# Software pipelining of the projection phase: the next block's normalisation and row transposes are started inside the current block, with the x loads and weight fold reordered to suit

A Trainium2 kernel in raw Bass, reviewed for correctness before it was run.

## The reference

~~~python
import numpy as np
import jax
import jax.numpy as jnp
def _softmax(x, axis=-1):
    return jax.nn.softmax(x, axis=axis)
def _gelu(x):
    return jax.nn.gelu(x, approximate=True)
def _silu(x):
    return jax.nn.silu(x)
def _sigmoid(x):
    return jax.nn.sigmoid(x)
def _layernorm(x, axis=-1, eps=1e-05):
    m = jnp.mean(x, axis=axis, keepdims=True)
    v = jnp.var(x, axis=axis, keepdims=True)
    return (x - m) / jnp.sqrt(v + eps)
def _scatter_add(tgt, idx, src, axis=0):
    return tgt.at[idx].add(src)
def _segment_sum(src, seg, n):
    return jax.ops.segment_sum(src, seg, n)
kernel_name = 'mk_seq_preln_d1_jaxref_r4_5abbea'
def setup_inputs(seed: int=0):
    np.random.seed(seed)
    _w = jnp.asarray
    def _L0_attn_setup():
        import jax, jax.numpy as jnp
        import numpy as np
        import math
        B, T, C = (2, 512, 256)
        H, L = (16, 64)
        DH = C // H
        DHE = DH // 2
        THETA = 10000.0
        def _rope_cache(t, dim):
            inv_freq = 1.0 / THETA ** (jnp.arange(0, dim, 2, dtype=jnp.float32) / dim)
            freqs = jnp.arange(t, dtype=jnp.float32)[:, None] * inv_freq[None, :]
            emb = jnp.concatenate((freqs, freqs), axis=-1)
            return (jnp.cos(emb), jnp.sin(emb))
        def _apply_rope(x, cos, sin):
            x1 = x[..., 0::2]
            x2 = x[..., 1::2]
            rot = jnp.stack((-x2, x1), axis=-1).reshape(x.shape)
            return x * cos[None, None] + rot * sin[None, None]
        key = jax.random.key(seed)
        ks = jax.random.split(key, 10)
        s = 0.02
        return {'x': jax.random.normal(ks[0], (B, T, C), jnp.float32), 'Wq_down': jax.random.normal(ks[1], (C, H * L), jnp.float32) * s, 'Wk_down': jax.random.normal(ks[2], (C, H * L), jnp.float32) * s, 'Wv_down': jax.random.normal(ks[3], (C, H * L), jnp.float32) * s, 'Wq_up_c': jax.random.normal(ks[4], (L, DHE), jnp.float32) * s, 'Wq_up_e': jax.random.normal(ks[5], (L, DHE), jnp.float32) * s, 'Wk_up_c': jax.random.normal(ks[6], (L, DHE), jnp.float32) * s, 'Wk_up_e': jax.random.normal(ks[7], (L, DHE), jnp.float32) * s, 'Wv_up': jax.random.normal(ks[8], (L, DH), jnp.float32) * s, 'Wc': jax.random.normal(ks[9], (C, C), jnp.float32) * s}
    _L0_attn_in = _L0_attn_setup()
    def _L0_ffn_setup():
        import jax, jax.numpy as jnp
        import numpy as np
        HIDDEN = 256
        NUM_EXPERTS = 8
        TOP_K = 2
        B, S = (4, 256)
        key = jax.random.key(seed)
        ks = jax.random.split(key, 8)
        H, E = (HIDDEN, NUM_EXPERTS)
        sc = lambda fan_in: 1.0 / np.sqrt(fan_in)
        x = jax.random.normal(ks[0], (B, S, H), dtype=jnp.float32)
        Wr = jax.random.uniform(ks[1], (H, E), minval=-sc(H), maxval=sc(H), dtype=jnp.float32)
        br = jax.random.uniform(ks[2], (E,), minval=-sc(H), maxval=sc(H), dtype=jnp.float32)
        W1 = jax.random.uniform(ks[3], (E, H, 2 * H), minval=-sc(H), maxval=sc(H), dtype=jnp.float32)
        b1 = jax.random.uniform(ks[4], (E, 2 * H), minval=-sc(H), maxval=sc(H), dtype=jnp.float32)
        W2 = jax.random.uniform(ks[5], (E, 2 * H, H), minval=-sc(2 * H), maxval=sc(2 * H), dtype=jnp.float32)
        b2 = jax.random.uniform(ks[6], (E, H), minval=-sc(2 * H), maxval=sc(2 * H), dtype=jnp.float32)
        return {'x': x, 'Wr': Wr, 'br': br, 'W1': W1, 'b1': b1, 'W2': W2, 'b2': b2}
    _L0_ffn_in = _L0_ffn_setup()
    _d = {'L0_attn_x': _L0_attn_in['x'], 'L0_attn_Wq_down': _L0_attn_in['Wq_down'], 'L0_attn_Wk_down': _L0_attn_in['Wk_down'], 'L0_attn_Wv_down': _L0_attn_in['Wv_down'], 'L0_attn_Wq_up_c': _L0_attn_in['Wq_up_c'], 'L0_attn_Wq_up_e': _L0_attn_in['Wq_up_e'], 'L0_attn_Wk_up_c': _L0_attn_in['Wk_up_c'], 'L0_attn_Wk_up_e': _L0_attn_in['Wk_up_e'], 'L0_attn_Wv_up': _L0_attn_in['Wv_up'], 'L0_attn_Wc': _L0_attn_in['Wc'], 'L0_ffn_Wr': _L0_ffn_in['Wr'], 'L0_ffn_br': _L0_ffn_in['br'], 'L0_ffn_W1': _L0_ffn_in['W1'], 'L0_ffn_b1': _L0_ffn_in['b1'], 'L0_ffn_W2': _L0_ffn_in['W2'], 'L0_ffn_b2': _L0_ffn_in['b2']}
    _x0 = _d['L0_attn_x']
    _d['L0_attn_x'] = jax.random.normal(jax.random.fold_in(jax.random.key(seed), 1), (4, 2048, 256), dtype=_x0.dtype)
    del _x0
    return _d
def reference(L0_attn_x, L0_attn_Wq_down, L0_attn_Wk_down, L0_attn_Wv_down, L0_attn_Wq_up_c, L0_attn_Wq_up_e, L0_attn_Wk_up_c, L0_attn_Wk_up_e, L0_attn_Wv_up, L0_attn_Wc, L0_ffn_Wr, L0_ffn_br, L0_ffn_W1, L0_ffn_b1, L0_ffn_W2, L0_ffn_b2):
    def _L0_attn_ref(x, Wq_down, Wk_down, Wv_down, Wq_up_c, Wq_up_e, Wk_up_c, Wk_up_e, Wv_up, Wc):
        import jax, jax.numpy as jnp
        import numpy as np
        import math
        B, T, C = (2, 512, 256)
        H, L = (16, 64)
        DH = C // H
        DHE = DH // 2
        THETA = 10000.0
        def _rope_cache(t, dim):
            inv_freq = 1.0 / THETA ** (jnp.arange(0, dim, 2, dtype=jnp.float32) / dim)
            freqs = jnp.arange(t, dtype=jnp.float32)[:, None] * inv_freq[None, :]
            emb = jnp.concatenate((freqs, freqs), axis=-1)
            return (jnp.cos(emb), jnp.sin(emb))
        def _apply_rope(x, cos, sin):
            x1 = x[..., 0::2]
            x2 = x[..., 1::2]
            rot = jnp.stack((-x2, x1), axis=-1).reshape(x.shape)
            return x * cos[None, None] + rot * sin[None, None]
        b, t, c = x.shape
        q_lat = (x @ Wq_down).reshape(b, t, H, L)
        k_lat = (x @ Wk_down).reshape(b, t, H, L)
        v_lat = (x @ Wv_down).reshape(b, t, H, L)
        q_c = jnp.einsum('bthl,ld->bhtd', q_lat, Wq_up_c)
        q_e = jnp.einsum('bthl,ld->bhtd', q_lat, Wq_up_e)
        k_c = jnp.einsum('bthl,ld->bhtd', k_lat, Wk_up_c)
        k_e = jnp.einsum('bthl,ld->bhtd', k_lat, Wk_up_e)
        v = jnp.einsum('bthl,ld->bhtd', v_lat, Wv_up)
        cos, sin = _rope_cache(t, DHE)
        q = jnp.concatenate([q_c, _apply_rope(q_e, cos, sin)], axis=-1)
        k = jnp.concatenate([k_c, _apply_rope(k_e, cos, sin)], axis=-1)
        scale = 1.0 / math.sqrt(DH)
        scores = jnp.einsum('bhqd,bhkd->bhqk', q, k) * scale
        causal = jnp.tril(jnp.ones((t, t), dtype=bool))
        scores = jnp.where(causal[None, None], scores, -jnp.inf)
        att = jax.nn.softmax(scores, axis=-1)
        y = jnp.einsum('bhqk,bhkd->bhqd', att, v)
        y = y.transpose(0, 2, 1, 3).reshape(b, t, c)
        return y @ Wc
    def _L0_ffn_ref(x, Wr, br, W1, b1, W2, b2):
        import jax, jax.numpy as jnp
        import numpy as np
        HIDDEN = 256
        NUM_EXPERTS = 8
        TOP_K = 2
        B, S = (4, 256)
        B_, S_, H = x.shape
        xf = x.reshape(-1, H)
        logits = xf @ Wr + br
        topk_w, topk_idx = jax.lax.top_k(logits, TOP_K)
        topk_w = jax.nn.softmax(topk_w, axis=-1)
        gate = jnp.sum(jax.nn.one_hot(topk_idx, NUM_EXPERTS, dtype=xf.dtype) * topk_w[..., None], axis=1)
        h = jax.nn.relu(jnp.einsum('th,ehf->etf', xf, W1) + b1[:, None, :])
        y = jnp.einsum('etf,efh->eth', h, W2) + b2[:, None, :]
        out = jnp.einsum('te,eth->th', gate, y)
        return out.reshape(B_, S_, H)
    x = L0_attn_x
    x = x + _L0_attn_ref(_layernorm(x, axis=-1), L0_attn_Wq_down, L0_attn_Wk_down, L0_attn_Wv_down, L0_attn_Wq_up_c, L0_attn_Wq_up_e, L0_attn_Wk_up_c, L0_attn_Wk_up_e, L0_attn_Wv_up, L0_attn_Wc)
    x = x + _L0_ffn_ref(_layernorm(x, axis=-1), L0_ffn_Wr, L0_ffn_br, L0_ffn_W1, L0_ffn_b1, L0_ffn_W2, L0_ffn_b2)
    return x
_drawn_inputs = setup_inputs
def setup_inputs(seed=0):
    import zlib
    import numpy as np
    out = dict(_drawn_inputs(seed))
    spreads = {}
    factors = {'L0_attn_Wq_down': 8.0,
     'L0_attn_Wk_down': 8.0,
     'L0_attn_Wv_down': 8.0,
     'L0_attn_Wq_up_c': 8.0,
     'L0_attn_Wq_up_e': 8.0,
     'L0_attn_Wk_up_c': 8.0,
     'L0_attn_Wk_up_e': 8.0,
     'L0_attn_Wv_up': 8.0,
     'L0_attn_Wc': 8.0,
     'L0_ffn_b1': 39.026,
     'L0_ffn_b2': 21.235,
     'L0_ffn_br': 8.0,
     'L0_ffn_W1': 2.785}
    for name, (base, spread) in spreads.items():
        noise = np.random.default_rng([zlib.crc32(name.encode()), seed]).standard_normal(out[name].shape)
        drawn = base * np.exp(spread * noise) if base else spread * noise
        out[name] = jnp.asarray(drawn.astype(out[name].dtype))
    for name, factor in factors.items():
        out[name] = (out[name] * factor).astype(out[name].dtype)
    return out
~~~

## The kernel before

This version passed the check below.

Parts that the change does not touch are left out, as marked.

~~~python
from contextlib import ExitStack
import concourse.bass as bass
from concourse import mybir
P = 128
B, T, C = 4, 2048, 256
H, L, DH = 16, 64, 16
DHE = DH // 2
E, F = 8, 512
EPS = 1e-5
TB = 512
TILES = TB // P
CH = T // TB
NB = B * CH
QT = T // P
CC = C // P
HP = H // 2
GH = 4
HG = H // GH
NG = B * HG
VW = DH + 1
PARTS = 3
PRIMED = 1
ALU = mybir.AluOpType
ACT = mybir.ActivationFunctionType
AX = mybir.AxisListType
# ... lines 26 to 29 left out
RSQRT_MAGIC = float(0x5F3759DF)
class Steps:
    def __init__(self, engine, sem, base=0):
        self.engine, self.sem, self.base, self.n = engine, sem, base, 0
    def done(self, instruction):
        instruction.then_inc(self.sem, 1)
        self.n += 1
        self.engine.wait_ge(self.sem, self.base + self.n)
def layer_norm_stats(nc, steps, x, stats, mv, var, rstd, tmp, alone):
    for j in range(TILES):
        last = nc.vector.bn_stats(stats[:, j, :], x[:, j, :])
# ... lines 41 to 56 left out
LN_STEPS = 5 + 9
def three_products(nc, out, stationary, moving, first, last):
    (s_hi, s_lo), (m_hi, m_lo) = stationary, moving
    nc.tensor.matmul(out, s_lo, m_hi, start=first, stop=False, skip_group_check=True)
    nc.tensor.matmul(out, s_hi, m_lo, start=False, stop=False, skip_group_check=True)
    return nc.tensor.matmul(out, s_hi, m_hi, start=False, stop=last, skip_group_check=True)
def make_identity(nc, eng, ident, sem):
    nc.gpsimd.memset(ident[:, :], 0.0).then_inc(sem, 1)
    eng.wait_ge(sem, 1)
    nc.gpsimd.affine_select(out=ident[:, :], in_=ident[:, :], compare_op=ALU.not_equal, fill=1.0, base=0,
                            pattern=[[-1, P]], channel_multiplier=1).then_inc(sem, 1)
def project(nc, x, downs, ups, rope_cos, rope_sin, parts_dram, v_dram):
    NDOWN = 3
    with ExitStack() as ctx:
        def sb(name, shape, dt):
            return ctx.enter_context(nc.sbuf_tensor(name, shape, dt))
        def sem(name):
            return ctx.enter_context(nc.semaphore(name))
        def bank(name):
            return ctx.enter_context(nc.psum_tensor(name, [P, 512], F32))
# ... lines 77 to 95 left out
        swapped = sb("swapped", [P, 2, TB], F32)
        turned = sb("turned", [P, 2, TB], F32)
        rest = sb("rest", [P, 4, TB], F32)
        parts = sb("parts", [P, 2, 4, PARTS, TB], BF16)
        v_out = sb("v_out", [P, 2, HG, TILES, GH, VW], F32)
        ps_t = [bank(f"ps_t{i}") for i in range(CC)]
        ps_p = [bank(f"ps_p{i}") for i in range(4)]
        ps_v = [bank(f"ps_v{i}") for i in range(2)]
        ident_made = sem("ident_made")
        up_clear = sem("up_clear")
        ups_in = sem("ups_in")
        downs_in = sem("downs_in")
        rope_in = sem("rope_in")
        down_turned = sem("down_turned")
        down_copied = sem("down_copied")
        folded = sem("folded")
        w_hi_made = sem("w_hi_made")
        w_made = sem("w_made")
        ones_set = sem("ones_set")
        x_in = [sem(f"x_in{u}") for u in range(2)]
        dve_step = sem("dve_step1")
        dve_alone = sem("dve_alone1")
        pool_alone = sem("pool_alone1")
        xn_made = sem("xn_made1")
        xt_turned = sem("xt_turned1")
        xt_hi_made = sem("xt_hi_made1")
        xt_lo_made = sem("xt_lo_made1")
        projected = sem("projected")
        v_projected = sem("v_projected")
        raw_copied = sem("raw_copied")
        part1_made = sem("part1_made")
        plain_rest = sem("plain_rest")
        part2_made = sem("part2_made")
        part3_made = sem("part3_made")
        swap_made = sem("swap_made")
        sine_made = sem("sine_made")
        raw_read = sem("raw_read")
        turned_made = sem("turned_made")
        v_copied = sem("v_copied")
        parts_out = [sem(f"parts_out{u}") for u in range(2)]
        v_stored = [sem(f"v_stored{u}") for u in range(2)]
        x_v = x.rearrange("b (c j p) d -> (b c) p j d", p=P, j=TILES)
        PROJ = [(0, 0), (1, 0), (0, 1), (1, 1)]
        block = ctx.enter_context(nc.Block())
        @block.sync
        def _(sp):
            for u in range(2):
                sp.sem_inc(parts_out[u], 16 * PRIMED)
                sp.sem_inc(v_stored[u], 16 * PRIMED)
            for m in range(NDOWN):
                sp.dma_start(down[:, m, :, :], downs[m].rearrange("(a p) n -> p a n", p=P)).then_inc(downs_in, 16)
            sp.wait_ge(up_clear, 2)
            for m, halves in enumerate(ups):
                for half, w in enumerate(halves):
                    for h2 in range(2):
                        rows = slice(h2 * L, (h2 + 1) * L)
                        to = up[rows, m, half, h2, :] if m < 2 else up_v[rows, h2, :]
                        sp.dma_start(to, w).then_inc(ups_in, 16)
            def load_x(n, u):
                sp.dma_start(xin[:, u, :, :], x_v[n, :, :, :]).then_inc(x_in[u], 16)
            def store(n, u):
                sp.wait_ge(part3_made, 4 * n + 4 + PRIMED)
                for i, (t, half) in enumerate(PROJ):
                    to = parts_dram[t, :, half, :, :, bass.ds(n * TB, TB)]
                    sp.dma_start(to.rearrange("s j h n -> (j h) s n"),
                                 parts[:, u, i, :, :]).then_inc(parts_out[u], 16)
                sp.wait_ge(v_copied, 2 * n + 2 + PRIMED)
                sp.dma_start(v_dram[:, :, bass.ds(n * TILES, TILES), :, :].rearrange("a p j h d -> p a (j h d)"),
                             v_out[:, u, :, :, :, :].rearrange("p a j h d -> p a (j h d)")).then_inc(v_stored[u], 16)
            for u in range(2):
                load_x(u, u)
            with sp.Fori(0, NB // 2 - 1) as k:
                for u in range(2):
                    store(2 * k + u, u)
                    sp.wait_ge(xn_made, 2 * k + u + 1)
                    load_x(2 * k + 2 + u, u)
            for u in range(2):
                store(NB - 2 + u, u)
            for u in range(2):
                sp.wait_ge(parts_out[u], NB // 2 * 4 * 16 + 16 * PRIMED)
                sp.wait_ge(v_stored[u], NB // 2 * 16 + 16 * PRIMED)
        @block.gpsimd
        def _(pool):
            pool.sem_inc(part3_made, PRIMED)
            nc.gpsimd.memset(up[:, :, :, :, :], 0.0).then_inc(up_clear, 1)
            nc.gpsimd.memset(up_v[:, :, :], 0.0).then_inc(up_clear, 1)
            make_identity(nc, pool, ident, ident_made)
            nc.gpsimd.memset(v_out[:, :, :, :, :, :], 1.0).then_inc(ones_set, 1)
            for table, src in ((cos, rope_cos), (sin, rope_sin)):
                pool.dma_start(table[:, :], src).then_inc(rope_in, 16)
            pool.wait_ge(rope_in, 2 * 16)
            with pool.Fori(0, B) as b:
                with pool.Fori(0, CH // 2) as c2:
                    for u in range(2):
                        n = (b * (CH // 2) + c2) * 2 + u
                        for i in range(2):
                            pool.wait_ge(swap_made, 2 * n + i + 1)
                            pool.sem_inc(pool_alone, 1)
                            nc.gpsimd.tensor_tensor(out=swapped[:, i, :], in0=swapped[:, i, :],
                                                    in1=sin[:, bass.ds((c2 * 2 + u) * TB, TB)],
                                                    op=ALU.mult).then_inc(sine_made, 1)
                        for i in range(4):
                            pool.wait_ge(part2_made, 4 * n + i + 1)
                            if i == 0:
                                pool.wait_ge(parts_out[u], (b * (CH // 2) + c2) * (4 * 16) + 16 * PRIMED)
                            nc.gpsimd.tensor_tensor(out=parts[:, u, i, 2, :], in0=rest[:, i, :],
                                                    in1=parts[:, u, i, 1, :],
                                                    op=ALU.subtract).then_inc(part3_made, 1)
        @block.scalar
        def _(act):
            act.sem_inc(raw_copied, PRIMED)
            act.sem_inc(v_copied, PRIMED)
            for g in range(NDOWN * 4):
                act.wait_ge(down_turned, g + 1)
                nc.scalar.copy(down_t[:, g // 4, 2 * (g % 4):2 * (g % 4) + 2, :].rearrange("p a n -> p (a n)"),
                               ps_p[g % 4][:, :]).then_inc(down_copied, 1)
            for m in range(NDOWN):
                act.wait_ge(folded, m + 1)
                nc.scalar.copy(w_hi[:, m, :, :].rearrange("p a n -> p (a n)"), ps_p[m][:, :]).then_inc(w_hi_made, 1)
            act.wait_ge(ones_set, 1)
            with act.Fori(0, NB // 2) as k:
                for u in range(2):
                    n = 2 * k + u
                    for a in range(CC):
                        act.wait_ge(xt_turned, CC * n + a + 1 + PRIMED)
                        nc.scalar.copy(xt_hi[:, u, a, :], ps_t[a][:, :]).then_inc(xt_hi_made, 1)
                    act.wait_ge(parts_out[u], k * (4 * 16) + 16 * PRIMED)
                    act.wait_ge(v_stored[u], k * 16 + 16 * PRIMED)
                    for i in range(2):
                        act.wait_ge(projected, 4 * n + i + 1)
                        nc.scalar.copy(parts[:, u, i, 0, :], ps_p[i][:, :]).then_inc(part1_made, 1)
                    act.wait_ge(raw_read, 2 * n + PRIMED)
                    for i in range(2):
                        act.wait_ge(projected, 4 * n + i + 3)
                        nc.scalar.copy(raw[:, i, :], ps_p[2 + i][:, :]).then_inc(raw_copied, 1)
                    for j in range(2):
                        act.wait_ge(v_projected, 2 * n + j + 1)
                        for s in range(2):
                            last = nc.scalar.copy(
                                v_out[:, u, :, 2 * j + s, :, 0:DH],
                                ps_v[j][:, s * C:(s + 1) * C].rearrange("p (a h d) -> p a h d", a=HG, h=GH))
                        last.then_inc(v_copied, 1)
                    for i in range(2):
                        act.wait_ge(turned_made, 2 * n + i + 1)
                        nc.scalar.copy(parts[:, u, 2 + i, 0, :], turned[:, i, :]).then_inc(part1_made, 1)
        @block.vector
        def _(dve):
            for s in (raw_read, plain_rest, xt_lo_made):
                dve.sem_inc(s, PRIMED)
            for m in range(NDOWN):
                dve.wait_ge(w_hi_made, m + 1)
                nc.vector.tensor_tensor(out=w_lo[:, m, :, :].rearrange("p a n -> p (a n)"), in0=ps_p[m][:, :],
                                        in1=w_hi[:, m, :, :].bitcast(F32).rearrange("p a n -> p (a n)"),
                                        op=ALU.subtract).then_inc(w_made, 1)
            dve.wait_ge(rope_in, 2 * 16)
            STEPS = LN_STEPS + 2
            with dve.Fori(0, B) as b:
                with dve.Fori(0, CH // 2) as c2:
                    for u in range(2):
                        k = b * (CH // 2) + c2
                        n = 2 * k + u
                        steps = Steps(dve, dve_step, n * STEPS)
                        dve.wait_ge(x_in[u], 16 * k + 16)
                        layer_norm_stats(nc, steps, xin[:, u, :, :], stats, mv, var, rstd, tmp, dve_alone)
                        dve.wait_ge(xt_turned, CC * n + PRIMED)
                        for j in range(TILES):
                            last = nc.vector.tensor_scalar(xn[:, u, j, :], xin[:, u, j, :], mv[:, j, 0:1],
                                                           rstd[:, j:j + 1], ALU.subtract, ALU.mult)
                        last.then_inc(xn_made, 1)
                        for a in range(CC):
                            dve.wait_ge(xt_hi_made, CC * n + a + 1)
                            nc.vector.tensor_tensor(out=xt_lo[:, u, a, :], in0=ps_t[a][:, :],
                                                    in1=xt_hi[:, u, a, :].bitcast(F32),
                                                    op=ALU.subtract).then_inc(xt_lo_made, 1)
                        dve.wait_ge(part3_made, 4 * n + PRIMED)
                        for i in range(2):
                            dve.wait_ge(part1_made, 4 * n + i + 1)
                            last = nc.vector.tensor_tensor(out=rest[:, i, :], in0=ps_p[i][:, :],
                                                           in1=parts[:, u, i, 0, :], op=ALU.subtract)
                            last.then_inc(plain_rest, 1)
                            dve.wait_ge(plain_rest, 2 * n + i + 1 + PRIMED)
                            nc.vector.tensor_copy(parts[:, u, i, 1, :], rest[:, i, :]).then_inc(part2_made, 1)
                        for i in range(2):
                            dve.wait_ge(raw_copied, 2 * n + i + 1 + PRIMED)
                            dve.sem_inc(dve_alone, 1)
                            nc.vector.stream_shuffle(swapped[:, i, :], raw[:, i, :],
                                                     [j ^ H for j in range(32)]).then_inc(swap_made, 1)
                            nc.vector.tensor_tensor(out=turned[:, i, :], in0=raw[:, i, :],
                                                    in1=cos[:, bass.ds((c2 * 2 + u) * TB, TB)],
                                                    op=ALU.mult).then_inc(raw_read, 1)
                        for i in range(2):
                            dve.wait_ge(raw_read, 2 * n + i + 1 + PRIMED)
                            dve.wait_ge(sine_made, 2 * n + i + 1)
                            nc.vector.tensor_tensor(out=turned[:, i, :], in0=turned[:, i, :],
                                                    in1=swapped[:, i, :], op=ALU.add).then_inc(turned_made, 1)
                        for i in range(2):
                            dve.wait_ge(part1_made, 4 * n + i + 3)
                            steps.done(nc.vector.tensor_tensor(out=rest[:, 2 + i, :], in0=turned[:, i, :],
                                                               in1=parts[:, u, 2 + i, 0, :], op=ALU.subtract))
                            nc.vector.tensor_copy(parts[:, u, 2 + i, 1, :],
                                                  rest[:, 2 + i, :]).then_inc(part2_made, 1)
                        assert steps.n == STEPS
        @block.tensor
        def _(pe):
            pe.sem_inc(xt_turned, PRIMED)
            pe.wait_ge(ident_made, 2)
            pe.wait_ge(downs_in, NDOWN * 16)
            for g in range(NDOWN * 4):
                if g >= 4:
                    pe.wait_ge(down_copied, g - 3)
                for s in range(2):
                    pair = 2 * (g % 4) + s
                    for a in range(CC):
                        at = s * C + a * P
                        last = nc.tensor.transpose(ps_p[g % 4][:, at:at + P],
                                                   down[:, g // 4, a, pair * P:(pair + 1) * P], ident[:, :])
                last.then_inc(down_turned, 1)
            pe.wait_ge(down_copied, NDOWN * 4)
            pe.wait_ge(ups_in, 5 * 2 * 16)
            for m in range(NDOWN):
                for a in range(CC):
                    for pair in range(HP):
                        to = ps_p[m][:, a * C:(a + 1) * C]
# ... lines 319 to 327 left out
                last.then_inc(folded, 1)
            pe.wait_ge(w_made, NDOWN)
            with pe.Fori(0, NB // 2) as k:
                for u in range(2):
                    n = 2 * k + u
                    pe.wait_ge(xn_made, n + 1)
                    pe.wait_ge(xt_lo_made, CC * n + PRIMED)
                    for a in range(CC):
                        for j in range(TILES):
                            last = nc.tensor.transpose(ps_t[a][:, j * P:(j + 1) * P],
                                                       xn[:, u, j, a * P:(a + 1) * P], ident[:, :])
                        last.then_inc(xt_turned, 1)
                    pe.wait_ge(xt_lo_made, CC * n + CC + PRIMED)
                    for i, (m, half) in enumerate(PROJ):
                        pe.wait_ge(plain_rest if i < 2 else raw_copied, 2 * n + PRIMED)
                        for a in range(CC):
                            cols = slice(half * P, (half + 1) * P)
                            last = three_products(nc, ps_p[i][:, :],
                                                  (w_hi[:, m, a, cols], w_lo[:, m, a, cols]),
                                                  (xt_hi[:, u, a, :], xt_lo[:, u, a, :]), a == 0, a == CC - 1)
                        last.then_inc(projected, 1)
                    pe.wait_ge(v_copied, 2 * n + PRIMED)
                    for j in range(TILES):
                        for a in range(CC):
# ... lines 352 to 356 left out
                        if j % 2:
                            last.then_inc(v_projected, 1)
STACK = 6 * DH
ROWS = STACK + PARTS
EARLY = 12
NEG = -3.0e38
RING = 3
AHEAD = 12
# ... lines 365 to 432 left out
def attend(nc, parts_dram, v_dram, minus_dram, y_dram):
    STEPS, PLAN, EARLY_PIECES, LATE_AHEAD, width = attention_plan()
    NSTEP = len(STEPS)
    NITEM = 2 * NSTEP
    PLACES = {"max": 1, "turn_max": 2, "turn_out": 1}
    NRING = sum(PLACES.get(e[0], 0) for e in PLAN)
    NDIAG = 2 * QT
    assert NRING % RING == 0 and NSTEP % 4 == 0
    NEARLY = len(EARLY_PIECES) + PLACES["turn_max"]
    RING0 = NEARLY + AHEAD
    CHAIN_STEPS = 4
    LOADS = 10
    with ExitStack() as ctx:
        def sb(name, shape, dt):
            return ctx.enter_context(nc.sbuf_tensor(name, shape, dt))
        def sem(name):
            return ctx.enter_context(nc.semaphore(name))
# ... lines 450 to 465 left out
        ps_s = [ctx.enter_context(nc.psum_tensor(f"ps_s{i}", [P, 2, 512], F32)) for i in range(2)]
        ps_m = [ctx.enter_context(nc.psum_tensor(f"ps_m{i}", [P, 512], F32)) for i in range(RING)]
        ps_o = ctx.enter_context(nc.psum_tensor("ps_o", [P, 512], F32))
# ... lines 469 to 491 left out
        block = ctx.enter_context(nc.Block())
        def windows(eng, body):
            with eng.Fori(0, NG // 2 - 1) as k:
                for u in range(2):
# ... lines 496 to 506 left out
        def _(sp):
# ... lines 508 to 526 left out
            def place_minus(u, late, number):
                lo, n = (EARLY, QT - EARLY) if late else (0, EARLY)
                sp.dma_start(minus_dram[late][:, :, :, :].rearrange("s h k n -> (h k) s n"),
                             minus_rows[0:GH * n, :, :]).then_inc(rows_out, 16)
                sp.wait_ge(rows_out, 16 * number)
                sp.dma_start(q_st[STACK:ROWS, u, :, lo * P:(lo + n) * P],
# ... lines 533 to 535 left out
            place_minus(0, False, 1)
            def body(w, u, last):
                if not last:
                    sp.wait_ge(summed, NSTEP * w + 4 * PRIMED)
# ... lines 540 to 552 left out
            for i in range(2):
                sp.wait_ge(y_stored[i], 16 * (NG * CH // 2 + PRIMED))
        @block.gpsimd
        def _(pool):
# ... lines 557 to 560 left out
            nc.gpsimd.affine_select(out=causal[:, TB - P:TB], in_=causal[:, TB - P:TB], compare_op=ALU.is_ge,
                                    fill=NEG, base=0, pattern=[[-1, P]],
                                    channel_multiplier=1).then_inc(causal_made, 1)
            def body(w, u, last):
                diag = 0
                for s, (c, kt) in enumerate(STEPS):
# ... lines 567 to 580 left out
        def _(act):
            act.sem_inc(exp_made, 2 * PRIMED)
            act.sem_inc(out_copied, PRIMED)
            def body(w, u, last):
                for e, _ in plan_of(last):
                    if e[0] == "scores":
# ... lines 587 to 593 left out
                        nc.scalar.activation(prob[:, s % 4, 2 * pair:2 * pair + 2, lo:TB],
                                             ps_s[n % 2][:, :, lo:TB], ACT.Exp,
                                             scale=DH ** -0.5).then_inc(exp_made, 1)
                    elif e[0] == "sum" and STEPS[e[1]][1] == (STEPS[e[1]][0] + 1) * TILES - 1:
                        s = e[1]
                        act.wait_ge(summed, NSTEP * w + s + 1 + 4 * PRIMED)
                        nc.scalar.copy(out_sb[:, STEPS[s][0] % 2, :], ps_o[:, :]).then_inc(out_copied, 1)
            windows(act, body)
        @block.vector
        def _(dve):
# ... lines 604 to 619 left out
            def split_minus(steps, late):
# ... lines 621 to 626 left out
                steps.done(nc.vector.tensor_copy(parts[1], rest))
                nc.vector.tensor_tensor(out=parts[2], in0=rest, in1=parts[1], op=ALU.subtract).then_inc(minus_made, 1)
            def copy_minus(bank, late):
                n = QT - EARLY if late else EARLY
                src = bank[:, :].bitcast(BF16)[0:GH * n, 0:PARTS * P].rearrange("p (s n) -> p s n", s=PARTS)
                nc.vector.tensor_copy(minus_rows[0:GH * n, :, :], src).then_inc(piece_taken, 2)
            for i, e in enumerate(EARLY_PIECES):
                dve.wait_ge(piece_made, i + 1)
# ... lines 635 to 640 left out
            for i, e in enumerate(LATE_AHEAD, NEARLY):
                dve.wait_ge(piece_made, i + 1)
                take(e, i % RING).then_inc(piece_taken, 1)
            def body(w, u, last):
                steps = Steps(dve, dve_step, CHAIN_STEPS + 2 * CHAIN_STEPS * w)
                for e, ring in plan_of(last):
# ... lines 647 to 661 left out
                    elif e[0] == "turn_out":
                        c = e[1]
                        src = bank[:, :].rearrange("p (j h d) -> p j h d", j=TILES, h=GH)
                        dve.wait_ge(piece_made, n + 1)
                        nc.vector.reciprocal(rec[:, c % 2, :, :], src[:, :, :, DH]).then_inc(rec_made, 1)
                        dve.wait_ge(rec_made, CH * w + c + 1)
                        dve.wait_ge(y_stored[c % 2], 16 * (2 * w + c // 2) + 16 * PRIMED)
                        nc.vector.tensor_tensor(out=y_sb[:, c % 2, :, :, :], in0=src[:, :, :, 0:DH],
                                                in1=rec[:, c % 2, :, :].unsqueeze(3).broadcast_to([P, TILES, GH, DH]),
                                                op=ALU.mult).then_inc(piece_taken, 1)
            windows(dve, body)
        @block.tensor
        def _(pe):
# ... lines 675 to 695 left out
            for i, e in enumerate(LATE_AHEAD, NEARLY):
                pe.wait_ge(piece_taken, i + 1)
                piece(e, ps_m[i % RING], 0).then_inc(piece_made, 1)
            def body(w, u, last):
                ahead = False
                for e, ring in plan_of(last):
# ... lines 702 to 718 left out
                    elif e[0] == "sum":
# ... lines 720 to 723 left out
                        if kt == 0:
                            pe.wait_ge(out_copied, CH * w + c + PRIMED)
                        pe.wait_ge(exp_made, NITEM * w + 2 * s + 2 + 2 * PRIMED)
                        if r >= 0:
# ... lines 728 to 733 left out
                    elif e[0] == "turn_out":
                        c = e[1]
                        pe.wait_ge(out_copied, CH * w + c + 1 + PRIMED)
                        pe.wait_ge(piece_taken, n + 1)
                        pe.sem_inc(pe_alone, 1)
# ... lines 739 to 754 left out
WCH = 512
W_PER_LOOP = 2
def mix(nc, x, y_dram, wc, wr, br, w1, w2, w_sb, logits, xt_dram, x1_dram):
    w_hi, w_lo = w_sb
    with ExitStack() as ctx:
        def sb(name, shape, dt):
            return ctx.enter_context(nc.sbuf_tensor(name, shape, dt))
        def sem(name):
            return ctx.enter_context(nc.semaphore(name))
        def bank(name):
            return ctx.enter_context(nc.psum_tensor(name, [P, 512], F32))
# ... lines 766 to 818 left out
        block = ctx.enter_context(nc.Block())
        def pipeline(eng, first, second):
            first(0, 0, 0)
            with eng.Fori(0, NB // 2 - 1) as k:
# ... lines 823 to 830 left out
        def _(sp):
# ... lines 832 to 836 left out
            def load(n, u):
                sp.dma_start(y_in[:, u, :, :], y_v[n, :, :, :]).then_inc(y_loaded[u], 16)
                sp.dma_start(x_in[:, u, :, :], x_v[n, :, :, :]).then_inc(y_loaded[u], 16)
            def load_weights(k):
                sp.wait_ge(w_lo_made, 2 * W_PER_LOOP * k + PRIMED)
                sp.sem_inc(sp_alone, 1)
                for i in range(W_PER_LOOP):
                    sp.dma_start(raw[:, i, :], w1_v[W_PER_LOOP * k + i, :, :]).then_inc(raw_in, 16)
                    sp.dma_start(raw[:, W_PER_LOOP + i, :].rearrange("p (o c) -> p o c", c=C),
                                 w2_v[W_PER_LOOP * k + i, :, :, :]).then_inc(raw_in, 16)
            def store_x1(n, u):
                sp.wait_ge(x1_made, 2 * n + 2 + PRIMED)
                sp.sem_inc(sp_alone, 1)
                sp.dma_start(x1_v[n, :, :, :], x_in[:, u, :, :]).then_inc(x1_stored, 16)
            def store_xt(n):
                sp.wait_ge(lo_made, CC * n + CC + PRIMED)
                sp.sem_inc(sp_alone, 1)
                sp.dma_start(xt_dram[0, n, :, :, :], xt_hi[:, 0, :, :].bitcast(F32)).then_inc(xt_stored, 16)
                sp.dma_start(xt_dram[1, n, :, :, :], xt_lo[:, 0, :, :].bitcast(F32)).then_inc(xt_stored, 16)
            def turn_over(n, u):
                store_x1(n, u)
# ... lines 858 to 883 left out
        def _(pool):
# ... lines 885 to 887 left out
            with pool.Fori(0, NB // 2) as k:
                def split(i):
# ... lines 890 to 892 left out
                    nc.gpsimd.tensor_copy(w_hi[:, bass.ds(chunk, 1), :].rearrange("p a n -> p (a n)"),
                                          raw[:, i, :]).then_inc(w_hi_made, 1)
                    pool.wait_ge(w_hi_made, 2 * W_PER_LOOP * k + i + 1)
                    pool.sem_inc(pool_alone, 1)
                    nc.gpsimd.tensor_tensor(
                        out=w_lo[:, bass.ds(chunk, 1), :].rearrange("p a n -> p (a n)"), in0=raw[:, i, :],
                        in1=w_hi[:, bass.ds(chunk, 1), :].bitcast(F32).rearrange("p a n -> p (a n)"),
                        op=ALU.subtract).then_inc(w_lo_made, 1)
                for u in range(2):
                    n = 2 * k + u
                    for i in range(W_PER_LOOP):
                        split(W_PER_LOOP * u + i)
                    for a in range(CC):
                        pool.wait_ge(hi_made, CC * n + a + 1)
                        nc.gpsimd.tensor_tensor(out=xt_lo[:, 0, a, :], in0=xt[:, 0, a, :],
                                                in1=xt_hi[:, 0, a, :].bitcast(F32),
                                                op=ALU.subtract).then_inc(lo_made, 1)
        @block.scalar
        def _(act):
            act.wait_ge(weights_in, 3 * 16)
            def first(n, u, k):
                for a in range(CC):
                    act.wait_ge(y_turned, CC * n + a + 1)
                    nc.scalar.copy(yt[:, 0, a, :], ps_t[a][:, :]).then_inc(yt_made, 1)
            def second(n, u, k):
                act.wait_ge(lo_made, CC * n + PRIMED)
                for a in range(CC):
                    act.wait_ge(xn_turned, CC * n + a + 1)
                    nc.scalar.copy(xt[:, 0, a, :], ps_u[a][:, :]).then_inc(xt_made, 1)
                act.wait_ge(routed, n + 1)
                nc.scalar.activation(by_expert[:, :], ps_r[0:E, :], ACT.Identity,
# ... lines 924 to 926 left out
        def _(dve):
            NSTEP = LN_STEPS
            dve.sem_inc(logits_made, PRIMED)
            dve.sem_inc(x1_made, PRIMED)
            def first(n, u, k):
                steps = Steps(dve, dve_step, n * NSTEP)
                dve.wait_ge(y_loaded[u], 32 * (k + 1))
                for i in range(2):
                    dve.wait_ge(mixed, 2 * n + i + 1)
                    part = x_in[:, u, 2 * i:2 * i + 2, :].rearrange("p j d -> p (j d)")
                    nc.vector.tensor_tensor(out=part, in0=ps_x[i][:, :], in1=part, op=ALU.add).then_inc(x1_made, 1)
                dve.wait_ge(x1_made, 2 * n + 2 + PRIMED)
                dve.sem_inc(dve_alone, 1)
                layer_norm_stats(nc, steps, x_in[:, u, :, :], stats, mv, var, rstd, tmp, dve_alone)
                for j in range(TILES):
                    last = nc.vector.tensor_scalar(y_in[:, u, j, :], x_in[:, u, j, :], mv[:, j, 0:1],
                                                   rstd[:, j:j + 1], ALU.subtract, ALU.mult)
                last.then_inc(xn_made, 1)
                dve.wait_ge(xn_made, n + 1)
                dve.sem_inc(dve_alone, 1)
            def second(n, u, k):
                dve.wait_ge(xt_stored, 32 * n + 32 * PRIMED)
                for a in range(CC):
                    dve.wait_ge(xt_made, CC * n + a + 1)
                    nc.vector.tensor_copy(xt_hi[:, 0, a, :], xt[:, 0, a, :]).then_inc(hi_made, 1)
                dve.wait_ge(logits_turned, n + 1)
                nc.vector.tensor_copy(logits[:, bass.ds(n * TILES, TILES), :],
# ... lines 954 to 957 left out
        def _(pe):
            pe.wait_ge(ident_made, 2)
            pe.wait_ge(weights_in, 3 * 16)
            def turn(banks, u):
                for a in range(CC):
# ... lines 963 to 965 left out
                    yield last
            def first(n, u, k):
                pe.wait_ge(y_loaded[u], 32 * (k + 1))
                for last in turn(ps_t, u):
# ... lines 970 to 981 left out
            def second(n, u, k):
                pe.wait_ge(xn_made, n + 1)
                for last in turn(ps_u, u):
                    last.then_inc(xn_turned, 1)
# ... lines 986 to 999 left out
def experts(nc, w_sb, logits, b1, b2, xt_dram, x1_dram, out):
    w_hi, w_lo = w_sb
    FO = F // P
    HALF = NB // 2 * W_PER_LOOP
    with ExitStack() as ctx:
        def sb(name, shape, dt):
            return ctx.enter_context(nc.sbuf_tensor(name, shape, dt))
        def sem(name):
            return ctx.enter_context(nc.semaphore(name))
# ... lines 1009 to 1026 left out
        ps_h = [ctx.enter_context(nc.psum_tensor(f"ps_h{i}", [P, 512], F32)) for i in range(2)]
        ps_y = [ctx.enter_context(nc.psum_tensor(f"ps_y{i}", [P, 512], F32)) for i in range(4)]
# ... lines 1029 to 1044 left out
        LAYERS = [(e, f) for e in range(E) for f in range(FO)]
        NL = len(LAYERS)
        GATHER = 2 * TILES
        ACCS = GATHER * E
        block = ctx.enter_context(nc.Block())
        @block.sync
        def _(sp):
            def load(n, u):
                sp.dma_start(xt_hi[:, u, :, :].bitcast(F32), xt_dram[0, n, :, :, :]).then_inc(block_in[u], 16)
                sp.dma_start(xt_lo[:, u, :, :].bitcast(F32), xt_dram[1, n, :, :, :]).then_inc(block_in[u], 16)
                sp.dma_start(acc[:, u, :, :], x1_v[n, :, :, :]).then_inc(block_in[u], 16)
            def store(n, u, k):
                sp.wait_ge(acc_step, ACCS * n + ACCS + 2 * GATHER)
                sp.sem_inc(sp_alone, 1)
# ... lines 1059 to 1093 left out
        def _(dve):
# ... lines 1095 to 1116 left out
            nc.vector.tensor_tensor(out=ratio[:, :], in0=best[1][:, :], in1=best[0][:, :],
                                    op=ALU.subtract).then_inc(distance_made, 1)
            dve.wait_ge(ratio_made, 1)
            steps.done(nc.vector.tensor_scalar(share[1][:, :], ratio[:, :], 1.0, None, ALU.add))
# ... lines 1121 to 1129 left out
            with dve.Fori(0, NB // 2) as k:
                for u in range(2):
# ... lines 1132 to 1134 left out
                    nc.vector.tensor_copy(gate[:, u, :, :],
                                          gates[:, bass.ds(n * TILES, TILES), :]).then_inc(gate_copied, 1)
                    def gather(e, m):
                        for product in range(2):
# ... lines 1139 to 1197 left out
def transformer_block(nc, w, out):
    parts_dram = nc.dram_tensor("parts_dram", (2, PARTS, 2, DHE, H, B * T), BF16).ap()
    v_dram = nc.dram_tensor("v_dram", (HG, P, B * T // P, GH, VW), F32).ap()
    minus_dram = [nc.dram_tensor(f"minus_dram{late}", (PARTS, GH, n, P), BF16).ap()
                  for late, n in enumerate((EARLY, QT - EARLY))]
    y_dram = nc.dram_tensor("y_dram", (B * T, C), F32).ap()
# ... lines 1204 to 1207 left out
    xt_dram = nc.dram_tensor("xt_dram", (2, NB, P, CC, TB), F32).ap()
    x1_dram = nc.dram_tensor("x1_dram", (B * T, C), F32).ap()
    with ExitStack() as ctx:
        w_sb = [ctx.enter_context(nc.sbuf_tensor(f"experts_{half}", [P, 2 * E * F * C // (P * WCH), WCH], F32R))
                for half in ("hi", "lo")]
        logits = ctx.enter_context(nc.sbuf_tensor("logits", [P, NB * TILES, E], F32))
# ... lines 1214 to 1216 left out
_INS = ["L0_attn_x", "L0_attn_Wq_down", "L0_attn_Wk_down", "L0_attn_Wv_down", "L0_attn_Wq_up_c",
        "L0_attn_Wq_up_e", "L0_attn_Wk_up_c", "L0_attn_Wk_up_e", "L0_attn_Wv_up", "L0_attn_Wc",
        "L0_ffn_Wr", "L0_ffn_br", "L0_ffn_W1", "L0_ffn_b1", "L0_ffn_W2", "L0_ffn_b2"]
def kernel(**inputs):
# ... lines 1221 to 1230 left out
    args = {name: nc.dram_tensor(f"in_{name}", a.shape, mybir.dt.from_np(a.dtype), kind="ExternalInput").ap()
            for name, a in arrays.items()}
    out = nc.dram_tensor("out_0", (B, T, C), F32, kind="ExternalOutput").ap()
# ... lines 1234 to 1237 left out
~~~

## The change

The projection phase used to finish each 512-token block on the Vector and Scalar engines before touching the next one. This version adds a `pipeline` helper so that the layer norm of block n+1 on Vector, and the copy of its transposed rows on Scalar, are issued in the middle of block n, letting TensorE go on without waiting for the tail of the rotary and bf16-split work. The first x blocks are loaded before the up weights, block 0 is normalised before the weight fold needs Vector, and in the steady loop Sync issues the next x load ahead of the stores. The rotary shuffle moves ahead of the plain parts, and the two late `rest` steps get their own semaphore.

~~~diff
--- before.py
+++ after.py
@@ -113,8 +113,9 @@
         w_made = sem("w_made")
         ones_set = sem("ones_set")
         x_in = [sem(f"x_in{u}") for u in range(2)]
         dve_step = sem("dve_step1")
+        rest_step = sem("rest_step")
         dve_alone = sem("dve_alone1")
         pool_alone = sem("pool_alone1")
         xn_made = sem("xn_made1")
         xt_turned = sem("xt_turned1")
@@ -136,15 +137,25 @@
         v_stored = [sem(f"v_stored{u}") for u in range(2)]
         x_v = x.rearrange("b (c j p) d -> (b c) p j d", p=P, j=TILES)
         PROJ = [(0, 0), (1, 0), (0, 1), (1, 1)]
         block = ctx.enter_context(nc.Block())
+        def pipeline(eng, first, body):
+            first(0, 0, 0)
+            with eng.Fori(0, NB // 2 - 1) as k:
+                body(2 * k, 0, k, lambda: first(2 * k + 1, 1, k))
+                body(2 * k + 1, 1, k, lambda: first(2 * k + 2, 0, k + 1))
+            last = NB // 2 - 1
+            body(NB - 2, 0, last, lambda: first(NB - 1, 1, last))
+            body(NB - 1, 1, last, lambda: None)
         @block.sync
         def _(sp):
             for u in range(2):
                 sp.sem_inc(parts_out[u], 16 * PRIMED)
                 sp.sem_inc(v_stored[u], 16 * PRIMED)
             for m in range(NDOWN):
                 sp.dma_start(down[:, m, :, :], downs[m].rearrange("(a p) n -> p a n", p=P)).then_inc(downs_in, 16)
+            for u in range(2):
+                sp.dma_start(xin[:, u, :, :], x_v[u, :, :, :]).then_inc(x_in[u], 16)
             sp.wait_ge(up_clear, 2)
             for m, halves in enumerate(ups):
                 for half, w in enumerate(halves):
                     for h2 in range(2):
@@ -161,15 +172,13 @@
                                  parts[:, u, i, :, :]).then_inc(parts_out[u], 16)
                 sp.wait_ge(v_copied, 2 * n + 2 + PRIMED)
                 sp.dma_start(v_dram[:, :, bass.ds(n * TILES, TILES), :, :].rearrange("a p j h d -> p a (j h d)"),
                              v_out[:, u, :, :, :, :].rearrange("p a j h d -> p a (j h d)")).then_inc(v_stored[u], 16)
-            for u in range(2):
-                load_x(u, u)
             with sp.Fori(0, NB // 2 - 1) as k:
                 for u in range(2):
-                    store(2 * k + u, u)
                     sp.wait_ge(xn_made, 2 * k + u + 1)
                     load_x(2 * k + 2 + u, u)
+                    store(2 * k + u, u)
             for u in range(2):
                 store(NB - 2 + u, u)
             for u in range(2):
                 sp.wait_ge(parts_out[u], NB // 2 * 4 * 16 + 16 * PRIMED)
@@ -212,90 +221,91 @@
             for m in range(NDOWN):
                 act.wait_ge(folded, m + 1)
                 nc.scalar.copy(w_hi[:, m, :, :].rearrange("p a n -> p (a n)"), ps_p[m][:, :]).then_inc(w_hi_made, 1)
             act.wait_ge(ones_set, 1)
-            with act.Fori(0, NB // 2) as k:
-                for u in range(2):
-                    n = 2 * k + u
-                    for a in range(CC):
-                        act.wait_ge(xt_turned, CC * n + a + 1 + PRIMED)
-                        nc.scalar.copy(xt_hi[:, u, a, :], ps_t[a][:, :]).then_inc(xt_hi_made, 1)
-                    act.wait_ge(parts_out[u], k * (4 * 16) + 16 * PRIMED)
-                    act.wait_ge(v_stored[u], k * 16 + 16 * PRIMED)
-                    for i in range(2):
-                        act.wait_ge(projected, 4 * n + i + 1)
-                        nc.scalar.copy(parts[:, u, i, 0, :], ps_p[i][:, :]).then_inc(part1_made, 1)
-                    act.wait_ge(raw_read, 2 * n + PRIMED)
-                    for i in range(2):
-                        act.wait_ge(projected, 4 * n + i + 3)
-                        nc.scalar.copy(raw[:, i, :], ps_p[2 + i][:, :]).then_inc(raw_copied, 1)
-                    for j in range(2):
-                        act.wait_ge(v_projected, 2 * n + j + 1)
-                        for s in range(2):
-                            last = nc.scalar.copy(
-                                v_out[:, u, :, 2 * j + s, :, 0:DH],
-                                ps_v[j][:, s * C:(s + 1) * C].rearrange("p (a h d) -> p a h d", a=HG, h=GH))
-                        last.then_inc(v_copied, 1)
-                    for i in range(2):
-                        act.wait_ge(turned_made, 2 * n + i + 1)
-                        nc.scalar.copy(parts[:, u, 2 + i, 0, :], turned[:, i, :]).then_inc(part1_made, 1)
+            def turn_rows(n, u, k):
+                for a in range(CC):
+                    act.wait_ge(xt_turned, CC * n + a + 1 + PRIMED)
+                    nc.scalar.copy(xt_hi[:, u, a, :], ps_t[a][:, :]).then_inc(xt_hi_made, 1)
+            def body(n, u, k, start_next):
+                act.wait_ge(parts_out[u], k * (4 * 16) + 16 * PRIMED)
+                act.wait_ge(v_stored[u], k * 16 + 16 * PRIMED)
+                for i in range(2):
+                    act.wait_ge(projected, 4 * n + i + 1)
+                    nc.scalar.copy(parts[:, u, i, 0, :], ps_p[i][:, :]).then_inc(part1_made, 1)
+                act.wait_ge(raw_read, 2 * n + PRIMED)
+                for i in range(2):
+                    act.wait_ge(projected, 4 * n + i + 3)
+                    nc.scalar.copy(raw[:, i, :], ps_p[2 + i][:, :]).then_inc(raw_copied, 1)
+                for j in range(2):
+                    act.wait_ge(v_projected, 2 * n + j + 1)
+                    for s in range(2):
+                        last = nc.scalar.copy(
+                            v_out[:, u, :, 2 * j + s, :, 0:DH],
+                            ps_v[j][:, s * C:(s + 1) * C].rearrange("p (a h d) -> p a h d", a=HG, h=GH))
+                    last.then_inc(v_copied, 1)
+                start_next()
+                for i in range(2):
+                    act.wait_ge(turned_made, 2 * n + i + 1)
+                    nc.scalar.copy(parts[:, u, 2 + i, 0, :], turned[:, i, :]).then_inc(part1_made, 1)
+            pipeline(act, turn_rows, body)
         @block.vector
         def _(dve):
             for s in (raw_read, plain_rest, xt_lo_made):
                 dve.sem_inc(s, PRIMED)
-            for m in range(NDOWN):
-                dve.wait_ge(w_hi_made, m + 1)
-                nc.vector.tensor_tensor(out=w_lo[:, m, :, :].rearrange("p a n -> p (a n)"), in0=ps_p[m][:, :],
-                                        in1=w_hi[:, m, :, :].bitcast(F32).rearrange("p a n -> p (a n)"),
-                                        op=ALU.subtract).then_inc(w_made, 1)
-            dve.wait_ge(rope_in, 2 * 16)
-            STEPS = LN_STEPS + 2
-            with dve.Fori(0, B) as b:
-                with dve.Fori(0, CH // 2) as c2:
-                    for u in range(2):
-                        k = b * (CH // 2) + c2
-                        n = 2 * k + u
-                        steps = Steps(dve, dve_step, n * STEPS)
-                        dve.wait_ge(x_in[u], 16 * k + 16)
-                        layer_norm_stats(nc, steps, xin[:, u, :, :], stats, mv, var, rstd, tmp, dve_alone)
-                        dve.wait_ge(xt_turned, CC * n + PRIMED)
-                        for j in range(TILES):
-                            last = nc.vector.tensor_scalar(xn[:, u, j, :], xin[:, u, j, :], mv[:, j, 0:1],
-                                                           rstd[:, j:j + 1], ALU.subtract, ALU.mult)
-                        last.then_inc(xn_made, 1)
-                        for a in range(CC):
-                            dve.wait_ge(xt_hi_made, CC * n + a + 1)
-                            nc.vector.tensor_tensor(out=xt_lo[:, u, a, :], in0=ps_t[a][:, :],
-                                                    in1=xt_hi[:, u, a, :].bitcast(F32),
-                                                    op=ALU.subtract).then_inc(xt_lo_made, 1)
-                        dve.wait_ge(part3_made, 4 * n + PRIMED)
-                        for i in range(2):
-                            dve.wait_ge(part1_made, 4 * n + i + 1)
-                            last = nc.vector.tensor_tensor(out=rest[:, i, :], in0=ps_p[i][:, :],
-                                                           in1=parts[:, u, i, 0, :], op=ALU.subtract)
-                            last.then_inc(plain_rest, 1)
-                            dve.wait_ge(plain_rest, 2 * n + i + 1 + PRIMED)
-                            nc.vector.tensor_copy(parts[:, u, i, 1, :], rest[:, i, :]).then_inc(part2_made, 1)
-                        for i in range(2):
-                            dve.wait_ge(raw_copied, 2 * n + i + 1 + PRIMED)
-                            dve.sem_inc(dve_alone, 1)
-                            nc.vector.stream_shuffle(swapped[:, i, :], raw[:, i, :],
-                                                     [j ^ H for j in range(32)]).then_inc(swap_made, 1)
-                            nc.vector.tensor_tensor(out=turned[:, i, :], in0=raw[:, i, :],
-                                                    in1=cos[:, bass.ds((c2 * 2 + u) * TB, TB)],
-                                                    op=ALU.mult).then_inc(raw_read, 1)
-                        for i in range(2):
-                            dve.wait_ge(raw_read, 2 * n + i + 1 + PRIMED)
-                            dve.wait_ge(sine_made, 2 * n + i + 1)
-                            nc.vector.tensor_tensor(out=turned[:, i, :], in0=turned[:, i, :],
-                                                    in1=swapped[:, i, :], op=ALU.add).then_inc(turned_made, 1)
-                        for i in range(2):
-                            dve.wait_ge(part1_made, 4 * n + i + 3)
-                            steps.done(nc.vector.tensor_tensor(out=rest[:, 2 + i, :], in0=turned[:, i, :],
-                                                               in1=parts[:, u, 2 + i, 0, :], op=ALU.subtract))
-                            nc.vector.tensor_copy(parts[:, u, 2 + i, 1, :],
-                                                  rest[:, 2 + i, :]).then_inc(part2_made, 1)
-                        assert steps.n == STEPS
+            def fold_low():
+                for m in range(NDOWN):
+                    dve.wait_ge(w_hi_made, m + 1)
+                    nc.vector.tensor_tensor(out=w_lo[:, m, :, :].rearrange("p a n -> p (a n)"), in0=ps_p[m][:, :],
+                                            in1=w_hi[:, m, :, :].bitcast(F32).rearrange("p a n -> p (a n)"),
+                                            op=ALU.subtract).then_inc(w_made, 1)
+                dve.wait_ge(rope_in, 2 * 16)
+            def normalise(n, u, k):
+                steps = Steps(dve, dve_step, n * LN_STEPS)
+                dve.wait_ge(x_in[u], 16 * k + 16)
+                layer_norm_stats(nc, steps, xin[:, u, :, :], stats, mv, var, rstd, tmp, dve_alone)
+                dve.wait_ge(xt_turned, CC * n + PRIMED)
+                for j in range(TILES):
+                    last = nc.vector.tensor_scalar(xn[:, u, j, :], xin[:, u, j, :], mv[:, j, 0:1],
+                                                   rstd[:, j:j + 1], ALU.subtract, ALU.mult)
+                last.then_inc(xn_made, 1)
+                if isinstance(n, int) and n == 0:
+                    fold_low()
+            def body(n, u, k, start_next):
+                for a in range(CC):
+                    dve.wait_ge(xt_hi_made, CC * n + a + 1)
+                    nc.vector.tensor_tensor(out=xt_lo[:, u, a, :], in0=ps_t[a][:, :],
+                                            in1=xt_hi[:, u, a, :].bitcast(F32),
+                                            op=ALU.subtract).then_inc(xt_lo_made, 1)
+                start_next()
+                for i in range(2):
+                    dve.wait_ge(raw_copied, 2 * n + i + 1 + PRIMED)
+                    dve.sem_inc(dve_alone, 1)
+                    nc.vector.stream_shuffle(swapped[:, i, :], raw[:, i, :],
+                                             [j ^ H for j in range(32)]).then_inc(swap_made, 1)
+                    nc.vector.tensor_tensor(out=turned[:, i, :], in0=raw[:, i, :],
+                                            in1=cos[:, bass.ds(n % CH * TB, TB)],
+                                            op=ALU.mult).then_inc(raw_read, 1)
+                dve.wait_ge(part3_made, 4 * n + PRIMED)
+                for i in range(2):
+                    dve.wait_ge(part1_made, 4 * n + i + 1)
+                    last = nc.vector.tensor_tensor(out=rest[:, i, :], in0=ps_p[i][:, :],
+                                                   in1=parts[:, u, i, 0, :], op=ALU.subtract)
+                    last.then_inc(plain_rest, 1)
+                    dve.wait_ge(plain_rest, 2 * n + i + 1 + PRIMED)
+                    nc.vector.tensor_copy(parts[:, u, i, 1, :], rest[:, i, :]).then_inc(part2_made, 1)
+                for i in range(2):
+                    dve.wait_ge(raw_read, 2 * n + i + 1 + PRIMED)
+                    dve.wait_ge(sine_made, 2 * n + i + 1)
+                    nc.vector.tensor_tensor(out=turned[:, i, :], in0=turned[:, i, :],
+                                            in1=swapped[:, i, :], op=ALU.add).then_inc(turned_made, 1)
+                steps = Steps(dve, rest_step, 2 * n)
+                for i in range(2):
+                    dve.wait_ge(part1_made, 4 * n + i + 3)
+                    steps.done(nc.vector.tensor_tensor(out=rest[:, 2 + i, :], in0=turned[:, i, :],
+                                                       in1=parts[:, u, 2 + i, 0, :], op=ALU.subtract))
+                    nc.vector.tensor_copy(parts[:, u, 2 + i, 1, :], rest[:, 2 + i, :]).then_inc(part2_made, 1)
+            pipeline(dve, normalise, body)
         @block.tensor
         def _(pe):
             pe.sem_inc(xt_turned, PRIMED)
             pe.wait_ge(ident_made, 2)
~~~

## The check

The check is the build for the chip, then a run in the instruction-level simulator with its race detector on. The run must end, and the outputs must be finite and agree with the reference within bounds. The ways it can end:

A. it passes
B. a data race: two accesses to the same memory (SBUF, PSUM or DRAM) that nothing orders, a PSUM bank conflict among them
C. a semaphore race: a wait that different increments can meet, or an increment or clear that is not ordered with a wait and can change what the wait sees
D. deadlock or hang: instructions wait on each other for ever, whether the build finds the cycle, the simulator stops, or the run times out
E. NaN or inf turns up in an output or on the way
F. wrong values: finite, but they differ from the reference by more than the check allows
G. a read of memory that was never written or still holds another tile's data, or an access out of bounds
H. the build refuses the kernel: no space, an operand or instruction that the hardware rules do not allow, or a check of the builder such as low-precision accumulation
I. the chip stops the program with an error

## The review, before the run

The main risk is a cycle between engines, because Scalar and Vector now wait for block n+1 in the middle of block n.

**Deadlock.**
- Scalar's `start_next()` in body(n) waits for `xt_turned` of n+1. TensorE signals it after its own block n, `xn_made >= n+2` and `xt_lo_made >= 2n+3`.
- Vector supplies both at the head of body(n): two `xt_lo` subtractions, then normalise(n+1). That needs only `xt_hi_made >= 2n+2`, `xt_turned >= 2n+3` (block n's transposes) and x block n+1.
- Vector's tail of body(n) waits for `part1_made` 4n+3 and 4n+4, which Scalar issues after turn_rows(n+1). TensorE reaches those transposes before it waits for `xt_lo_made` 2n+5, so no cycle closes.
- Sync issues load(n+1) after `xn_made >= n` and store(n-2), both of which are behind Vector by then.
- At the start, normalise(0) needs `x_in[0]` at 16 and the primed `xt_turned` at 1. It cannot block `fold_low`, so TensorE gets `w_made` 3.

**Counts.**
- The Fori runs 7 trips: bodies 0..13 and firsts 1..14, then first 15 and bodies 14 and 15.
- `x_in` for first(2k+2, 0, k+1) is 16(k+2), matching k+2 loads. The last one, first(15, 1, 7), waits for 128 = 8·16.
- `dve_step` moves by `LN_STEPS` per block, the same stride `mix` uses for the same helper. `rest_step` starts at 2n with two steps per block.
- Final `parts_out` and `v_stored` totals are unchanged.

**Single buffers reused sooner.**
- `stats`, `mv`, `rstd`, `tmp`: normalise(n+1) overwrites what block n's `tensor_scalar` read. Body(n) first waits for `xt_hi_made`, which follows `xt_turned`, which follows TensorE's wait for `xn_made >= n+1`. This is ordered without an extra wait.
- `swapped`: the shuffle now precedes the `part3_made` wait. GpSimd's in-place product of n-1 was covered by `sine_made`. Vector's add was covered by `turned_made`, through Scalar's copy, then `part1_made`.
- `turned`: Scalar's read is covered by `part1_made`, Vector's own read by `steps.done` on `rest_step`.
- `rest`: still written only after `part3_made >= 4n+1`.
- `raw`: Scalar still waits for `raw_read >= 2n+1`, and the shuffle precedes the multiply that increments it.

**Double buffers.**
- `xn`, `xt_hi`, `xt_lo` and `xin` are indexed by u. The `xn` write waits for all transposes of the preceding block.
- `load_x` follows the `xn_made` of the block that used the slot.
- `parts` and `v_out` keep their `parts_out[u]` and `v_stored[u]` waits. Vector inherits the former through `part1_made`.

**PSUM.**
- `ps_t` is rewritten only after `xt_lo_made`, which follows Scalar's read of the bank.
- `ps_p[0..1]` are held by `plain_rest`, `ps_p[2..3]` by `raw_copied`, and `ps_v` by `v_copied`.
- In `fold_low`, Vector reads bank m after `w_hi_made`, and TensorE waits for `w_made`. This meets the Trainium skill's PSUM page, which asks that engines be kept apart by bank and quadrant.

**Early writes.** normalise(0) now writes `xn` and the statistics while weights are still being folded. This would matter if those tensors shared space with `down` or `down_t`. Estimated usage is about 165 KiB per partition, within the roughly 208 KiB the SBUF page gives, so sharing is unnecessary. The declarations themselves are hidden.

**Indices and numerics.** `cos[:, bass.ds(n % CH * TB, TB)]` selects c = n mod 4, with a largest start of 1536 and an end of 2048. GpSimd's nested loops give the same column for `sin`. Arithmetic is unchanged, and `rope_in` is still awaited before `cos` is used.

**Least trusted place.** `n % CH` on a loop expression: the old code used nested loops here, and nothing shown proves the builder lowers or bounds a remainder. The attention phase also flattens batch and head group into one loop, so similar index arithmetic probably exists already.

Chances: A 86%, B 5%, C 1%, D 2%, E 0.5%, F 1.5%, G 1%, H 2.5%, I 0.5%.

Forecast: A.

## The result

The version passed the check.

## Which parts matter

Each of these was run through the same check:

- the change without its part at lines 147 to 147 (from `sp.wait_ge(up_clear, 2)`) of the kernel before: deadlocked ("DeadlockException: Deadlock detected! / simulate(): machine quiescent with 11 timeline(s) still parked — deadlock: /   core 0 I-1067: parked on SemWait { wait: SyncWait { sync_type: semaphore, id: 109, ant_name: Some("w_made"), wait_mode: sem_ge_imm, wait_value: Some(3), wait_reg: None }, receive_overhead_ns: 12 }")
- the change without its part at lines 216 to 240 (from `with act.Fori(0, NB // 2) as k:`) of the kernel before: passed the check
- the change without its part at lines 245 to 297 (from `for m in range(NDOWN):`) of the kernel before: deadlocked ("DeadlockException: Deadlock detected! / simulate(): machine quiescent with 8 timeline(s) still parked — deadlock: /   core 0 I-14045: parked on SemWait { wait: SyncWait { sync_type: semaphore, id: 127, ant_name: Some("part3_made"), wait_mode: sem_ge_reg, wait_value: None, wait_reg: Some("SP_tmp_91") }, receive_overhead_ns: 0 }")

## Why

The risk is that Vector and Scalar now do work for block n+1 in the middle of block n. It holds because Vector's piece stands above the wait that Scalar's piece delays, and each piece still meets its inputs.

**Steady-state cycle.** Vector's body(n) starts with the two `xt_lo` subtractions, then `start_next()` runs normalise(n+1) and posts `xn_made`. Further down, Vector waits for `part1_made` at 4n+3. Scalar posts that after its own `start_next()`, which is turn_rows(n+1) and waits for TensorE's transposes of n+1. TensorE needs `xn_made` n+2 and `xt_lo_made` 2n+3, and Vector has posted both above its wait. TensorE can finish block n, since its waits on `plain_rest`, `raw_copied` and `v_copied` at 2n + PRIMED are met by block n-1.

The run without the Vector part shows the other side. There Vector keeps normalisation of block 1 below the `part1_made` wait of block 0. Vector waits for `part1_made` 3. Scalar posts it only after turn_rows(1), which waits for `xt_turned` 4. TensorE waits for `xn_made` 2, which Vector posts later in its own code. By this count the cycle closes in block 0. The message names Sync parked on `part3_made`, a bystander in `store`, which needs 5 and can see only 3.

The run without the Scalar part passed. With turn_rows(n+1) left at the head of the next block, `turned` of block n is copied first and nothing in Vector's body(n) needs `xt_hi` of n+1. The Scalar move is therefore a matter of schedule, while the Vector move is what makes it legal.

**Start.** On Vector, `fold_low()` now comes after normalise(0), which waits for `x_in[0]` at 16. Sync issues those loads ahead of `sp.wait_ge(up_clear, 2)`. The run without these lines had no first load at all, because the old one is removed as well. Vector waits for `x_in[0]`. Sync reaches its loop, waits for `xn_made` 1, and only after that issues a load. TensorE, parked on `w_made` 3, is the third victim, because `fold_low()` lies behind Vector's wait. Leaving the loads in their old place after the up weights should only cost time (not run).

**Single buffers.** `stats`, `mv` and `rstd` exist once. Body(n) waits for `xt_hi_made`, which follows TensorE's transposes, which follow `xn_made` of block n, before it calls `start_next()`. Calling it above the `xt_lo` loop would drop that path, and the `xt_turned` wait inside normalise comes after the statistics. From block 1 on, the preceding body's `part1_made` wait, which Scalar meets after turn_rows(n), would still give the order; for block 0 it would rest on the waits inside `layer_norm_stats`, which are not shown (not run). `swapped` and `turned` are now written before the `part3_made` wait. They are covered by `sine_made`, by Scalar's copy through `part1_made`, and by `steps.done` on `rest_step`. `rest` is still written after `part3_made >= 4n + PRIMED`.

**Counts.** The old `assert steps.n == STEPS` with `STEPS = LN_STEPS + 2` shows that normalisation takes exactly `LN_STEPS` steps, so the new base `n * LN_STEPS` is exact. Keeping the two late steps on `dve_step` would break it, because normalise(n+1) now runs between block n's normalisation and its two late steps (not run). The pipeline covers bodies 0 to 15 and firsts 0 to 15 once each.

**Index.** The pass shows that the builder takes `n % CH * TB` and that it selects the right rotary columns.

The evidence does not test each buffer ordering separately. For those the clean race detector and the argument above stand alone. `layer_norm_stats` is partly left out.

## On a chip

No chip run is shown. The Trainium skill's VectorE page reports stale same-engine reads on silicon when no semaphore separates two dependent Vector instructions. In the lines shown, the moved Vector work waits between such pairs, as in `dve.wait_ge(plain_rest, 2 * n + i + 1 + PRIMED)` and `steps.done`. The waits inside `layer_norm_stats`, whose `mv` and `rstd` the `tensor_scalar` reads, are not shown. Whether the new order is faster rests on nothing shown.

## The review in hindsight

The forecast was right. The deciding step was the deadlock trace. It placed Vector's two `xt_lo` subtractions and normalise(n+1) above the `part1_made` wait, and noted that TensorE reaches the transposes of n+1 after its own block n with those two inputs. The run without the Vector part breaks exactly this order and deadlocks.

The start-up step was right but left one supplier unnamed. "It cannot block `fold_low`" was stated from `x_in[0]` at 16 without quoting who supplies it. The lines that supply it are the two `xin` loads that Sync issues before `sp.wait_ge(up_clear, 2)`. Without them Sync waits for `xn_made` before any load, and Vector never reaches `fold_low()`.

The least trusted place, `n % CH`, proved harmless. The reuse of `mv` and `rstd` through `xt_hi_made` was traced soundly, though no run isolates it.

## What to carry to other kernels

When one engine's work for the next block is hoisted into the current block, list for every other engine what must be posted before its next wait, and check that the producer's hoisted work stands above the wait it feeds. Here the consumer's hoist (Scalar) without the producer's (Vector) deadlocked, while the producer's without the consumer's passed. When a start-up step is moved ahead of another, find the line that supplies its first input: without the early x loads, the old ones being removed too, the kernel stopped with TensorE parked on `w_made`, a semaphore two steps away from the missing load.
